# A change to a kernel

A Trainium2 kernel in raw Bass. Each change is traced through the code before it is run; then its result is given, and at the end why.

## The inputs

From the reference program:

~~~python
kernel_name = 'mk_decoder_preln_d1_seqx_r4_f8b758'
~~~

The reference program's inputs, by name, type and shape:

~~~text
x: float32 [16, 128, 256]
ctx_512: float32 [16, 128, 128]
L0_attn_w_qkv: float32 [3072, 256]
L0_attn_w_proj: float32 [256, 1024]
L0_attn_b_proj: float32 [256]
L0_xattn_Wq: float32 [256, 1024]
L0_xattn_Wk: float32 [128, 1024]
L0_xattn_Wv: float32 [128, 1024]
L0_xattn_Wo: float32 [1024, 256]
L0_xattn_bo: float32 [256]
L0_ffn_wi_w: float32 [1024, 256]
L0_ffn_wo_w: float32 [256, 1024]
L0_ffn_lora_As: float32 [8, 16, 256]
L0_ffn_lora_Bs: float32 [8, 1024, 16]
L0_ffn_top_k_indices: int32 [2]
L0_ffn_top_k_values: float32 [2]
~~~

## The kernel

This version passes the check below. Parts that the changes do not touch are left out, as marked.

~~~python
import numpy as np
import concourse.bass as bass
from concourse import mybir
from concourse.alu_op_type import AluOpType as ALU
F32 = mybir.dt.float32
F32R = mybir.dt.float32r
BF16 = mybir.dt.bfloat16
I16 = mybir.dt.int16
I32 = mybir.dt.int32
ACT = mybir.ActivationFunctionType
AX = mybir.AxisListType.X
P = 128
B, NT, D = 16, 128, 256
H, DH = 16, 64
E = H * DH
F = 1024
CTX = 128
RANK = 16
GB = 4
G = B // GB
TOK = GB * NT
KD = D // P
NP = H // 2
NF = F // P
FIX = 4096.0
GROW = 1.0 + 2.0 ** -22
LOW = -(8.0 * FIX - 1.0)
EPS = 1e-5
def sbuf_map(nc):
    state = {"at": (nc.sbuf_base + 63) // 64 * 64}
    def place(name, shape, dtype, at=None):
        nbytes = int(np.prod(shape[1:])) * mybir.dt.size(dtype)
        nbytes = (nbytes + 31) // 32 * 32
        if at is None:
            at = state["at"]
            state["at"] = at + nbytes
        return nc.alloc_sbuf_tensor_at(name, list(shape), dtype, offset=at), at, at + nbytes
    return place, state
def block_index(s):
    return 4 * s if s < 4 else 16 + 2 * (s - 4)
BLOCKS = block_index(8)
def build(nc, x, ctx, w_qkv, w_proj, b_proj, Wq, Wk, Wv, Wo, bo, wi_w, wo_w, lora_As, lora_Bs,
          top_i, top_v, out):
    place, mem = sbuf_map(nc)
    def sb(name, shape, dtype, at=None):
        return place(name, shape, dtype, at)[0]
# ... lines 47 to 50 left out
    wpT_hi = sb("wpT_hi", [P, NP, D], F32R)
    wpT_lo = sb("wpT_lo", [P, NP, D], F32R)
# ... lines 53 to 59 left out
    wo_hi = sb("wo_hi", [P, NP, D], F32R)
    wo_lo = sb("wo_lo", [P, NP, D], F32R)
# ... lines 62 to 67 left out
    v_sb = sb("v_sb", [P, GB, E], F32)
    q_sb = sb("q_sb", [P, 2, TOK], F32)
    k_sb = sb("k_sb", [P, 2, TOK], F32)
    e_sb = sb("e_sb", [P, 8, NT], F32)
    p_int = sb("p_int", [P, 8, NT], I16)
    y_sb = sb("y_sb", [P, 2, TOK], F32)
    aT_sb = sb("aT_sb", [P, 8, NT], F32)
    oT_hi = sb("oT_hi", [P, TOK], F32R)
    oT_lo = sb("oT_lo", [P, TOK], F32R)
    sgn = sb("sgn", [P, 2, TOK], BF16)
    ri = sb("ri", [P, 2, TOK], I16)
    near0 = sb("near0", [P, 2, TOK], F32)
    si = sb("si", [P, 2, TOK], I16)
    oi = sb("oi", [P, TOK], I16)
# ... lines 82 to 90 left out
    sums = sb("sums", [P, 8], F32)
    rsum = sb("rsum", [P, 8], F32)
# ... lines 93 to 123 left out
    banks = [nc.alloc_psum_tensor(f"bank{i}", [P, 512], F32) for i in range(8)]
# ... lines 125 to 127 left out
    t_ps = banks[6]
    o_ps = banks[7]
    one_ps = banks[2]
# ... lines 131 to 134 left out
    def sem(name):
        names.append(name)
        return nc.alloc_semaphore(name)
# ... lines 138 to 143 left out
    b_cT, b_chi, b_clo, b_blk, b_q, b_k, b_v = (
        sem(n) for n in ("b_cT", "b_chi", "b_clo", "b_blk", "b_q", "b_k", "b_v"))
    b_S, b_mx, b_nm, b_e, b_rs, b_p, b_T = (sem(n) for n in ("b_S", "b_mx", "b_nm", "b_e", "b_rs", "b_p", "b_T"))
    b_pT, b_av, b_ohi, b_olo, b_pj = (sem(n) for n in ("b_pT", "b_av", "b_ohi", "b_olo", "b_pj"))
    b_z, b_x = sem("b_z"), sem("b_x")
# ... lines 149 to 154 left out
    ln_bn, ln_mv, ln_xn, ln_T, ln_hi, ln_lo = (sem(n) for n in ("ln_bn", "ln_mv", "ln_xn", "ln_T", "ln_hi", "ln_lo"))
    g_veps = sem("g_veps")
    a_blk, a_sgn, a_ri, a_fx = sem("a_blk"), sem("a_sgn"), sem("a_ri"), sem("a_fx")
    a_S, a_y, a_near, a_si, a_clip, a_e = (sem(n) for n in ("a_S", "a_y", "a_near", "a_si", "a_clip", "a_e"))
    a_rs, a_rsc, a_p, a_T, a_aT = (sem(n) for n in ("a_rs", "a_rsc", "a_p", "a_T", "a_aT"))
    a_av, a_onear, a_oi, a_ohi, a_olo, a_pj = (sem(n) for n in ("a_av", "a_onear", "a_oi", "a_ohi", "a_olo", "a_pj"))
    a_z, a_zn, a_zi, a_zf, a_x = (sem(n) for n in ("a_z", "a_zn", "a_zi", "a_zf", "a_x"))
    def wait(eng, s, value):
        if isinstance(value, int) and value <= 0:
            return
        eng.wait_ge(s, value)
    PREP = []
# ... lines 167 to 172 left out
    B_CHUNKS = [(Wq.rearrange("(t p) e -> p t e", p=P)[:, i, :], wq_hi[:, i, :], wq_lo[:, i, :]) for i in range(KD)]
# ... lines 174 to 176 left out
    C_PREP = [("up", t, kt) for t in (0, 4) for kt in range(KD)] + [("down", t, None) for t in range(0, NF, 2)]
    C_PREP += [("lb1", t, None) for t in (0, 4)] + [("lb2", t, None) for t in (0, 4)] + [("la", 0, None)]
    with nc.Block() as block:
# ... lines 180 to 225 left out
            def inv_std(n):
                wait(pool, ln_mv, n + 1)
                nc.gpsimd.sem_inc(g_tick, 1)
                nc.gpsimd.tensor_scalar(veps[:, :], mv[:, :, 1], EPS, None, ALU.add).then_inc(g_veps, 1)
                wait(pool, g_veps, n + 1)
                nc.gpsimd.tensor_tensor(rstd[:, :], veps[:, :], mhalf[:, :], ALU.pow).then_inc(g_rstd, 1)
            def a_weights(n):
                wait(pool, a_rs, n + 1)
                nc.gpsimd.tensor_tensor(rsc[:, :], rsum[:, :], growth[:, :], ALU.mult).then_inc(a_rsc, 1)
                wait(pool, a_T, n)
                wait(pool, a_rsc, n + 1)
                nc.gpsimd.sem_inc(g_tick, 1)
                for t in range(8):
                    i = nc.gpsimd.tensor_scalar(p_int[:, t, :], e_sb[:, t, :], rsc[:, t:t + 1], -0.5,
                                                ALU.mult, ALU.add)
                i.then_inc(a_p, 1)
            def a_slot(g, s, first=False):
                if not (first and s == 0):
                    a_weights(NP * g + s - 1)
                if s == 2:
                    inv_std(g + 1)
# ... lines 247 to 263 left out
            def b_weights(n):
                wait(pool, b_rs, n + 1)
                wait(pool, b_T, n)
                nc.gpsimd.sem_inc(g_tick, 1)
                for t in range(8):
                    i = nc.gpsimd.tensor_scalar(p_f[:, t, :], e_sb[:, t, :], rsum[:, t:t + 1], 0.0, ALU.mult, ALU.add)
                i.then_inc(b_p, 1)
            def b_slot(g, s, first=False):
                if not (first and s == 0):
                    b_weights(NP * g + s - 1)
                if s == 4:
                    inv_std(G + g + 1)
# ... lines 276 to 292 left out
        def _(pe):
            def split3(out_, w_pair, m_pair, first, last, **kw):
                (wh, wl), (mh, ml) = w_pair, m_pair
                pe.matmul(out_, wl, mh, start=first, stop=False, **kw)
                pe.matmul(out_, wh, ml, start=False, stop=False, **kw)
                return pe.matmul(out_, wh, mh, start=False, stop=last, **kw)
# ... lines 299 to 315 left out
            def normed_T(n, prev_reads):
                wait(pe, ln_xn, n + 1)
                prev_reads()
                for kt in range(KD):
                    for b in range(GB):
                        last = pe.transpose(proj_ps[kt][:, b * P:(b + 1) * P], xn[:, b, kt * P:(kt + 1) * P],
                                            ident[:, :])
                    last.then_inc(ln_T, 1)
# ... lines 324 to 339 left out
            def a_transpose(n):
                wait(pe, a_p, n + 1)
                wait(pe, a_aT, n)
                for t in range(8):
                    last = pe.transpose(t_ps[:, t * 64:(t + 1) * 64].bitcast(BF16),
                                        p_int[:, t, :].bitcast(BF16), ident_b[:, :])
                last.then_inc(a_T, 1)
            def a_attend(n, p, v_count):
                wait(pe, a_aT, n + 1)
                wait(pe, a_fx, v_count)
                wait(pe, a_oi, n)
                for b in range(GB):
                    for hh in range(2):
                        h0 = (2 * p + hh) * DH
                        last = pe.matmul(o_ps[hh * DH:(hh + 1) * DH, b * P:(b + 1) * P], v_sb[:, b, h0:h0 + DH],
                                         aT_sb[:, GB * hh + b, :], start=True, stop=True)
                last.then_inc(a_av, 1)
            def project_out(n, p, ready, done, weights, y_free):
                wait(pe, ready, n + 1)
                if p == 0:
                    wait(pe, *y_free)
                for b in range(GB):
                    first = p == 0 and b % 2 == 0
                    last = split3(y_ps[b // 2][:, (b % 2) * D:(b % 2 + 1) * D],
                                  [t[:, b * P:(b + 1) * P] for t in (oT_hi, oT_lo)],
                                  [w[:, p, :] for w in weights], first, p == NP - 1, skip_group_check=True)
                last.then_inc(done, 1)
            def a_scores(n, s, blk):
                wait(pe, a_fx, blk)
                wait(pe, a_y, 2 * n)
                for b in range(GB):
                    for hh in range(2):
                        last = pe.matmul(s_ps[hh][:, b * P:(b + 1) * P],
                                         q_sb[hh * DH:(hh + 1) * DH, s % 2, b * P:(b + 1) * P],
                                         k_sb[hh * DH:(hh + 1) * DH, s % 2, b * P:(b + 1) * P],
                                         start=True, stop=True)
                        if b == GB - 1:
                            last.then_inc(a_S, 1)
            def a_slot(g, s, first=False, drain=False):
                n = NP * g + s
                base = block_index(s)
                if s > 0 and not drain:
                    a_block(g, base, s * P, True)
                    a_block(g, base + 1, E + s * P, True)
                lag2 = not (first and s < 2) and not (drain and s >= 2)
                if lag2 and (s > 0 or drain):
                    a_transpose(n - 2)
                if not (first and s < 3):
                    p = (s - 3) % NP
                    project_out(n - 3, p, a_olo, a_pj, (wpT_hi, wpT_lo), (a_z, 2 * g))
                if s == 0 and not drain:
                    a_block(g, base, s * P, True)
                    if lag2:
                        a_transpose(n - 2)
                    a_block(g, base + 1, E + s * P, True)
                if lag2:
                    p = (s - 2) % NP
                    gg = g if s >= 2 else g - 1
                    a_attend(n - 2, p, BLOCKS * gg + (block_index(1) + 4 if p < 4 else block_index(3) + 4))
                if s < 4 and not drain:
                    for i in range(2):
                        j = 2 * s + i
                        a_block(g, base + 2 + i, (j % 4, 2 * E + 512 * (j // 4)), False)
                if s == NP - 1:
                    normed_T(g + 1, lambda: wait(pe, a_ri, BLOCKS * (g + 1)))
                if not drain:
                    a_scores(n, s, BLOCKS * g + base + 2)
# ... lines 407 to 413 left out
            def b_block(g, s, what, i=0):
                if what == "q":
                    wait(pe, ln_lo, 2 * (G + g) + 2)
                    if s == 0:
                        wait(pe, b_clo, g + 1)
                    elif s <= 4:
                        wait(pe, b_v, 8 * g + 2 * s)
                    else:
                        wait(pe, b_k, NP * g + s)
                    for kt in range(KD):
                        last = split3(one_ps[:, :], [w[:, kt, s * P:(s + 1) * P] for w in (wq_hi, wq_lo)],
                                      [t[:, kt, :] for t in (xnT_hi, xnT_lo)], kt == 0, kt == KD - 1)
                elif what == "k":
                    if s < 4:
                        wait(pe, b_v, 8 * g + 2 * s + 1)
                    else:
                        wait(pe, b_q, NP * g + s + 1)
                    last = split3(one_ps[:, :], [w[:, s * P:(s + 1) * P] for w in (wk_hi, wk_lo)],
                                  [t[:, :] for t in (cT_hi, cT_lo)], True, True)
                else:
                    if i == 0:
                        wait(pe, b_q, NP * g + s + 1)
                    else:
                        wait(pe, b_k, NP * g + s + 1)
                    b, col = (2 * s + i) % 4, 512 * ((2 * s + i) // 4)
                    last = split3(one_ps[:, :], [t[:, b * P:(b + 1) * P] for t in (cT_hi, cT_lo)],
                                  [w[:, col:col + 512] for w in (wv_hi, wv_lo)], True, True)
                last.then_inc(b_blk, 1)
            def b_transpose(n):
                wait(pe, b_p, n + 1)
                if isinstance(n, int) and n == 0:
                    wait(pe, a_aT, NP * G)
                wait(pe, b_pT, n)
                for hh in range(2):
                    for b in range(GB):
                        last = pe.transpose(pT_ps[hh][:, b * P:(b + 1) * P], p_f[:, GB * hh + b, :], ident[:, :])
                last.then_inc(b_T, 1)
            def b_attend(n, p, v_count):
                wait(pe, b_pT, n + 1)
                wait(pe, b_v, v_count)
                if isinstance(n, int) and n == 0:
                    wait(pe, a_oi, NP * G)
                wait(pe, b_olo, n)
                for b in range(GB):
                    for hh in range(2):
                        h0 = (2 * p + hh) * DH
                        last = pe.matmul(o_ps[hh * DH:(hh + 1) * DH, b * P:(b + 1) * P], v_sb[:, b, h0:h0 + DH],
                                         aT_sb[:, GB * hh + b, :], start=True, stop=True)
                last.then_inc(b_av, 1)
            def b_scores(g, n, s):
                wait(pe, b_q, n + 1)
                wait(pe, b_k, n + 1)
                if isinstance(n, int) and n == 0:
                    wait(pe, a_y, 2 * NP * G)
                wait(pe, b_e, n)
                for b in range(GB):
                    for hh in range(2):
# ... lines 471 to 474 left out
                        if b == GB - 1:
                            last.then_inc(b_S, 1)
            def b_slot(g, s, first=False, drain=False):
                n = NP * g + s
                lag2 = not (first and s < 2) and not (drain and s >= 2)
                if s == 0 and not drain:
                    wait(pe, ld_ctx, 16 * (g + 1))
                    wait(pe, ln_lo, 2 * (G + g) + 1)
                    for b in range(GB):
                        last = pe.transpose(one_ps[:, b * P:(b + 1) * P], ctx_sb[:, b, :], ident[:, :])
                    last.then_inc(b_cT, 1)
                if s > 0 and not drain:
                    b_block(g, s, "q")
                if first and s < 3:
                    a_slot(G, s, drain=True)
                if lag2:
                    if s == 0:
                        wait(pe, ln_lo, 2 * (G + g) + 2)
                    b_transpose(n - 2)
                if s > 0 and s < 4 and not drain:
                    b_block(g, s, "v", 0)
                if not (first and s < 3):
                    project_out(n - 3, (s - 3) % NP, b_olo, b_pj, (wo_hi, wo_lo), (a_z, 2 * G) if first else (b_z, 2 * g))
                if not drain:
                    if s == 0:
                        b_block(g, s, "q")
                        b_block(g, s, "v", 0)
                    b_block(g, s, "k")
                if lag2:
                    p = (s - 2) % NP
                    gg = g if s >= 2 else g - 1
                    b_attend(n - 2, p, 8 * gg + (4 if p < 4 else 8))
                if not drain:
                    if s < 4:
                        b_block(g, s, "v", 1)
                    if s == NP - 1:
                        def free():
                            wait(pe, b_k, n + 1)
                            wait(pe, b_pT, n - 1)
                        normed_T(G + g + 1, free)
                    b_scores(g, n, s)
# ... lines 516 to 520 left out
            for s in range(3):
                b_slot(G, s, drain=True)
            pe.wait_ge(b_x, 2 * G)
            pe.wait_ge(g_lb, 10)
            for n, (what, t, kt) in enumerate(C_PREP):
# ... lines 526 to 541 left out
            def c_slot(g, s, first=False, drain=False):
                n = NF * g + s
                def up():
                    wait(pe, c_r1, n - 3)
                    u = up_ps[s % 4]
                    for kt in range(KD):
                        split3(u[:, :], [w[:, kt, s * P:(s + 1) * P] for w in (wiT_hi, wiT_lo)],
                               [t[:, kt, :] for t in (xnT_hi, xnT_lo)], kt == 0, False)
                    wait(pe, c_tlo, g + 1)
                    pe.matmul(u[:, :], lb1T[:, s * P:(s + 1) * P], lowT[:, :], start=False, stop=True).then_inc(c_u, 1)
# ... lines 552 to 569 left out
                if s == 0 and not drain:
                    wait(pe, ln_lo, 2 * (2 * G + g) + 2)
                    for kt in range(KD):
                        last = split3(low_ps[:, :], [w[:, kt, :] for w in (laT_hi, laT_lo)],
# ... lines 574 to 586 left out
        def _(act):
            for n, (what, t, kt) in enumerate(PREP):
                act.wait_ge(w_T, n + 1)
                dst = wqkvT_hi[:, kt, t * P:t * P + 512] if what == "qkv" else wpT_hi[:, t:t + 2, :].rearrange("p a d -> p (a d)")
                nc.scalar.activation(dst, banks[n % 8][:, :], ACT.Copy,
                                     scale=FIX * GROW if what == "qkv" else 1.0).then_inc(w_hi, 1)
            def xnT_high(n):
                for kt in range(KD):
                    wait(act, ln_T, 2 * n + kt + 1)
                    nc.scalar.copy(xnT_hi[:, kt, :], proj_ps[kt][:, :]).then_inc(ln_hi, 1)
            def sign_of(g, m):
                wait(act, a_blk, BLOCKS * g + m + 1)
                wait(act, a_ri, BLOCKS * g + m - 1)
                nc.scalar.activation(sgn[:, m % 2, :], proj_ps[m % 2][:, :], ACT.Sign).then_inc(a_sgn, 1)
            def a_slot(g, s, first=False, drain=False):
                n = NP * g + s
                base = block_index(s)
                if not drain:
                    if s > 0:
                        sign_of(g, base)
                        sign_of(g, base + 1)
                lag2 = not (first and s < 2) and not (drain and s >= 2)
                if lag2:
                    wait(act, a_T, n - 1)
                    wait(act, a_av, n - 2)
                    nc.scalar.activation(aT_sb[:, :, :].rearrange("p a t -> p (a t)"), t_ps[:, :].bitcast(I16),
                                         ACT.Copy, scale=1.0 / FIX).then_inc(a_aT, 1)
                if not drain and s == 0:
                    sign_of(g, base)
                    sign_of(g, base + 1)
                if (not (first and s == 0)) and not (drain and s >= 1):
                    wait(act, a_p, n - 1)
                    wait(act, a_rs, n - 1)
                    for i in range(2):
                        wait(act, a_clip, 2 * n - 1 + i)
                        for j in range(4):
                            t = 4 * i + j
                            last = nc.scalar.activation(e_sb[:, t, :], si[:, i, j * P:(j + 1) * P], ACT.Exp,
                                                        scale=1.0 / FIX, accum_out=sums[:, t:t + 1])
                        last.then_inc(a_e, 1)
                if not drain:
                    if s < 4:
                        sign_of(g, base + 2)
                        sign_of(g, base + 3)
                if lag2:
                    wait(act, a_oi, n - 1)
                    wait(act, a_pj, n - 2)
                    nc.scalar.copy(oT_hi[:, :], oi[:, :]).then_inc(a_ohi, 1)
                if not drain:
                    if s == NP - 1:
                        xnT_high(g + 1)
                    for i in range(2):
                        wait(act, a_S, 2 * n + i + 1)
                        wait(act, a_si, 2 * n + i - 1)
                        nc.scalar.copy(y_sb[:, i, :], s_ps[i][:, :]).then_inc(a_y, 1)
            xnT_high(0)
            for s in range(NP):
# ... lines 644 to 647 left out
            def b_slot(g, s, first=False, drain=False):
                n = NP * g + s
                lag2 = not (first and s < 2) and not (drain and s >= 2)
                if not drain:
                    if s == 0:
                        wait(act, b_cT, g + 1)
                        nc.scalar.copy(cT_hi[:, :], one_ps[:, :]).then_inc(b_chi, 1)
                    if first and s == 0:
                        a_slot(G, s, drain=True)
                    wait(act, b_S, 2 * n - 2)
                    wait(act, b_blk, BLOCKS * g + block_index(s) + 1)
                    if first and s < 2:
                        wait(act, a_S, 2 * (NP * G + s) - 2)
                    nc.scalar.copy(q_sb[:, s % 2, :], one_ps[:, :]).then_inc(b_q, 1)
                if first and s == 1:
                    a_slot(G, s, drain=True)
                if (not (first and s == 0)) and not (drain and s >= 1):
                    if first and s == 1:
                        wait(act, a_p, NP * G)
                    wait(act, b_p, n - 1)
                    wait(act, b_rs, n - 1)
                    for hh in range(2):
                        wait(act, b_nm, 2 * n - 1 + hh)
                        for t in range(GB * hh, GB * hh + GB):
                            last = nc.scalar.activation(e_sb[:, t, :], s_ps[hh][:, (t % 4) * P:(t % 4 + 1) * P], ACT.Exp,
                                                        bias=neg_max[:, t:t + 1], scale=DH ** -0.5,
                                                        accum_out=sums[:, t:t + 1])
                    last.then_inc(b_e, 1)
                if lag2:
                    wait(act, b_av, n - 1)
                    if first and s == 2:
                        wait(act, a_pj, NP * G)
                    wait(act, b_pj, n - 2)
                    nc.scalar.copy(oT_hi[:, :], o_ps[:, :]).then_inc(b_ohi, 1)
                if s == NP - 1:
                    xnT_high(G + g + 1)
# ... lines 684 to 688 left out
            for s in range(2):
                b_slot(G, s, drain=True)
            act.wait_ge(b_x, 2 * G)
            for n, (what, t, kt) in enumerate(C_PREP):
                act.wait_ge(cw_T, n + 1)
# ... lines 694 to 705 left out
            def c_slot(g, s, first=False, drain=False):
                n = NF * g + s
                if not (first and s < 1) and not (drain and s >= 1):
# ... lines 709 to 713 left out
                    wait(act, c_dn, n - 1)
                    nc.scalar.copy(oT_hi[:, :], hid[:, :]).then_inc(c_ghi, 1)
                if s == NF - 1:
                    xnT_high(2 * G + g + 1)
                if s == 0 and not drain:
                    wait(act, c_t, g + 1)
                    nc.scalar.copy(lowT[:, :], low_ps[0:96, :]).then_inc(c_thi, 1)
            for s in range(NF):
                c_slot(0, s, first=True)
# ... lines 723 to 727 left out
        def _(dve):
            V = nc.vector
            def norm_stats(n, g, batches=range(GB)):
                for b in batches:
                    i = V.bn_stats(bn_st[:, b, :], x_sb[:, bass.ds(g * GB + b, 1), :].rearrange("p a d -> p (a d)"))
                if GB - 1 in batches:
                    i.then_inc(ln_bn, 1)
            def add_rows(gp, j, z, done):
                xx = x_sb[:, bass.ds(gp * GB + 2 * j, 2), :].rearrange("p a d -> p (a d)")
                V.tensor_tensor(xx, xx, z, ALU.add).then_inc(done, 1)
            def norm_moments():
                for b in range(GB):
                    i = V.bn_aggr(mv[:, b, :], bn_st[:, b, :])
                i.then_inc(ln_mv, 1)
            def norm_apply(n, g, T_count, batches=range(GB)):
                wait(dve, T_count[0], T_count[1])
                wait(dve, g_rstd, n + 1)
                for b in batches:
                    i = V.tensor_scalar(xn[:, b, :], x_sb[:, bass.ds(g * GB + b, 1), :].rearrange("p a d -> p (a d)"),
                                        mv[:, b, 0:1], rstd[:, b:b + 1], ALU.subtract, ALU.mult)
                if GB - 1 in batches:
                    i.then_inc(ln_xn, 1)
# ... lines 750 to 756 left out
            for n, (what, t, kt) in enumerate(PREP):
# ... lines 758 to 762 left out
                V.scalar_tensor_tensor(lo, banks[n % 8][:, :], FIX * GROW if what == "qkv" else 1.0,
                                       hi.bitcast(F32), ALU.mult, ALU.subtract).then_inc(w_lo, 1)
            dve.wait_ge(ld_b, 16)
            dve.wait_ge(ld_xr, 48)
            V.tensor_scalar(bias_a[:, :], bias_a[:, :], FIX, None, ALU.mult).then_inc(idb, 1)
            def xnT_low(n):
                for kt in range(KD):
                    wait(dve, ln_hi, 2 * n + kt + 1)
                    V.tensor_tensor(xnT_lo[:, kt, :], proj_ps[kt][:, :], xnT_hi[:, kt, :].bitcast(F32),
                                    ALU.subtract).then_inc(ln_lo, 1)
            def fix_blocks(g, m, dsts, scales):
                for i in range(2):
                    wait(dve, a_sgn, BLOCKS * g + m + i + 1)
                    wait(dve, a_fx, BLOCKS * g + m + i - 1)
                    V.scalar_tensor_tensor(ri[:, i, :], sgn[:, i, :], -0.5, proj_ps[i][:, :],
                                           ALU.mult, ALU.add).then_inc(a_ri, 1)
                for i in range(2):
                    wait(dve, a_ri, BLOCKS * g + m + i + 1)
                    V.tensor_scalar(dsts[i], ri[:, i, :], LOW, scales[i], ALU.max, ALU.mult).then_inc(a_fx, 1)
            def qk(g, s, n):
                wait(dve, a_S, 2 * n - 2)
                m = block_index(s)
                fix_blocks(g, m, (q_sb[:, s % 2, :], k_sb[:, s % 2, :]), (1.0 / (FIX * DH ** 0.5), 1.0))
            def a_out(n):
                wait(dve, a_av, n + 1)
                V.tensor_scalar(near0[:, 0, :], o_ps[:, :], 0.5, -0.5, ALU.min, ALU.max).then_inc(a_onear, 1)
                wait(dve, a_onear, n + 1)
                V.scalar_tensor_tensor(oi[:, :], o_ps[:, :], GROW, near0[:, 0, :], ALU.mult,
                                       ALU.subtract).then_inc(a_oi, 1)
            def y_out(g):
                wait(dve, a_pj, NP * g)
                dve.wait_ge(wb_lo, len(B_CHUNKS))
                bias = bias_a[:, :].rearrange("p (a d) -> p a d", a=1).broadcast_to([P, 2, D])
                for j in range(2):
                    V.tensor_tensor(raw_b[:, j * TOK:(j + 1) * TOK].rearrange("p (a d) -> p a d", a=2),
                                    y_ps[j][:, :].rearrange("p (a d) -> p a d", a=2), bias, ALU.add).then_inc(a_z, 1)
            def fix_y(g, j, part):
                z, near = raw_b[:, j * TOK:(j + 1) * TOK], near0[:, j, :]
                count = 2 * (g - 1) + j + 1
                if part == 0:
                    wait(dve, a_z, count)
                    V.tensor_scalar(near, z, 0.5, -0.5, ALU.min, ALU.max).then_inc(a_zn, 1)
                    wait(dve, a_zn, count)
                    wait(dve, a_zf, count - 1)
                    V.scalar_tensor_tensor(zi[:, :], z, GROW, near, ALU.mult, ALU.subtract).then_inc(a_zi, 1)
                else:
                    wait(dve, a_zi, count)
                    V.tensor_scalar(z, zi[:, :], LOW, 1.0 / FIX, ALU.max, ALU.mult).then_inc(a_zf, 1)
                    wait(dve, a_zf, count)
                    if j == 1:
                        wait(dve, a_x, 2 * g - 1)
                    add_rows(g - 1, j, z, a_x)
            def between_groups(g, s, first, drain):
                if s == 1 and not drain:
                    norm_stats(g + 1, (g + 1) % G)
                if s == 2 and not drain:
                    norm_moments()
                if not first:
                    for slot, j, part in ((3, 0, 0), (4, 0, 1), (6, 1, 0), (7, 1, 1)):
                        if s == slot or drain and s == 2:
                            fix_y(g, j, part)
                if s in (3, 5) and not drain:
                    norm_apply(g + 1, (g + 1) % G, (ln_T, 2 * g + 2), (0, 1) if s == 3 else (2, 3))
            def a_slot(g, s, first=False, drain=False):
                n = NP * g + s
                base = block_index(s)
                lag2 = not (first and s < 2) and not (drain and s >= 2)
                if not drain:
                    if s == 2:
                        wait(dve, ln_bn, g + 2)
                    qk(g, s, n)
                if lag2:
                    a_out(n - 2)
                if (not (first and s == 0)) and not (drain and s >= 1):
                    wait(dve, a_e, 2 * n)
                    wait(dve, a_p, n - 1)
                    V.reciprocal(rsum[:, :], sums[:, :]).then_inc(a_rs, 1)
                if not drain and s < 4:
                    if s == 0 and not first:
                        wait(dve, a_av, NP * g - 4)
                    if s == 2:
                        wait(dve, a_av, NP * g)
                    fix_blocks(g, base + 2, [v_sb[:, j % 4, 512 * (j // 4):512 * (j // 4) + 512]
                                             for j in (2 * s, 2 * s + 1)], (1.0, 1.0))
                if s == 2 and not first:
                    y_out(g)
                if lag2:
                    wait(dve, a_ohi, n - 1)
                    V.tensor_tensor(oT_lo[:, :], oi[:, :], oT_hi[:, :].bitcast(F32), ALU.subtract).then_inc(a_olo, 1)
                if s == NP - 1:
                    xnT_low(g + 1)
                if not drain:
                    for i in range(2):
                        wait(dve, a_y, 2 * n + i + 1)
                        V.tensor_scalar(near0[:, i, :], y_sb[:, i, :], 0.5, -0.5, ALU.min, ALU.max).then_inc(a_near, 1)
                    for i in range(2):
                        wait(dve, a_near, 2 * n + i + 1)
                        V.scalar_tensor_tensor(si[:, i, :], y_sb[:, i, :], GROW, near0[:, i, :], ALU.mult,
                                               ALU.subtract).then_inc(a_si, 1)
                    for i in range(2):
                        wait(dve, a_si, 2 * n + i + 1)
                        V.tensor_scalar(si[:, i, :], si[:, i, :], LOW, None, ALU.max).then_inc(a_clip, 1)
                between_groups(g, s, first, drain)
            xnT_low(0)
            for s in range(NP):
                a_slot(0, s, first=True)
            with dve.Fori(1, G) as g:
                for s in range(NP):
                    a_slot(g, s)
            dve.wait_ge(ld_bb, 16)
            def b_slot(g, s, first=False, drain=False):
                n = NP * g + s
                lag2 = not (first and s < 2) and not (drain and s >= 2)
                if not drain:
                    if s == 0:
                        wait(dve, b_chi, g + 1)
                        V.tensor_tensor(cT_lo[:, :], one_ps[:, :], cT_hi[:, :].bitcast(F32), ALU.subtract).then_inc(b_clo, 1)
                    if s == 4:
                        wait(dve, ln_bn, G + g + 2)
                if first and s < 2:
                    a_slot(G, s, drain=True)
                if first and s == 2:
                    y_out(G)
                if first:
                    for slot, j, part in ((4, 0, 0), (4, 0, 1), (5, 1, 0), (5, 1, 1)):
                        if s == slot:
                            fix_y(G, j, part)
                if (not (first and s == 0)) and not (drain and s >= 1):
                    for hh in range(2):
                        wait(dve, b_S, 2 * n - 1 + hh)
                        half = slice(GB * hh, GB * hh + GB)
                        V.reduce_max(mx[:, half], s_ps[hh][:, :].rearrange("p (a t) -> p a t", a=GB), AX).then_inc(b_mx, 1)
                    for hh in range(2):
                        half = slice(GB * hh, GB * hh + GB)
                        wait(dve, b_mx, 2 * n - 1 + hh)
                        V.tensor_scalar(neg_max[:, half], mx[:, half], -DH ** -0.5, None, ALU.mult).then_inc(b_nm, 1)
                if lag2:
                    wait(dve, b_T, n - 1)
                    if first and s == 2:
                        wait(dve, a_av, NP * G)
                    wait(dve, b_av, n - 2)
                    for hh in range(2):
                        i = V.tensor_copy(aT_sb[:, GB * hh:GB * hh + GB, :].rearrange("p a t -> p (a t)"),
                                          pT_ps[hh][:, :])
                    i.then_inc(b_pT, 1)
                if s == 4 and not drain:
                    norm_moments()
                def v_rows(i):
                    j = 2 * s + i
                    wait(dve, b_blk, BLOCKS * g + block_index(s) + 2 + 2 * i)
                    V.tensor_copy(v_sb[:, j % 4, 512 * (j // 4):512 * (j // 4) + 512], one_ps[:, :]).then_inc(b_v, 1)
                if not drain:
                    av, count = (a_av, NP * G) if first else (b_av, NP * g)
                    if s == 0:
                        wait(dve, av, count - 4)
                    if s == 2:
                        wait(dve, av, count)
                    if s < 4:
                        v_rows(0)
                    if first and s < 2:
                        wait(dve, a_S, 2 * (NP * G + s) - 2)
                    wait(dve, b_S, 2 * n - 2)
                    wait(dve, b_blk, BLOCKS * g + block_index(s) + (3 if s < 4 else 2))
                    V.tensor_copy(k_sb[:, s % 2, :], one_ps[:, :]).then_inc(b_k, 1)
                if (not (first and s == 0)) and not (drain and s >= 1):
                    wait(dve, b_e, n)
                    if first and s == 1:
                        wait(dve, a_p, NP * G)
                    wait(dve, b_p, n - 1)
                    V.reciprocal(rsum[:, :], sums[:, :]).then_inc(b_rs, 1)
                if not drain and s < 4:
                    v_rows(1)
                if lag2:
                    wait(dve, b_ohi, n - 1)
                    V.tensor_tensor(oT_lo[:, :], o_ps[:, :], oT_hi[:, :].bitcast(F32), ALU.subtract).then_inc(b_olo, 1)
                if s == 2 and not first:
                    wait(dve, b_pj, NP * g)
                    bias = bias_b[:, :].rearrange("p (a d) -> p a d", a=1).broadcast_to([P, 2, D])
                    for j in range(2):
                        V.tensor_tensor(near0[:, j, :].rearrange("p (a d) -> p a d", a=2),
                                        y_ps[j][:, :].rearrange("p (a d) -> p a d", a=2), bias, ALU.add).then_inc(b_z, 1)
                    wait(dve, b_z, 2 * g)
                    for j in range(2):
                        add_rows(g - 1, j, near0[:, j, :], b_x)
                if not drain and s == 3:
                    wait(dve, b_x, 2 * g)
                    norm_stats(G + g + 1, (g + 1) % G)
                if not drain and s == 5:
                    norm_apply(G + g + 1, (g + 1) % G, (ln_T, 2 * (G + g) + 2))
                if first and s == 6:
                    wait(dve, a_x, 2 * G)
                if s == NP - 1:
                    xnT_low(G + g + 1)
            for s in range(NP):
                b_slot(0, s, first=True)
            with dve.Fori(1, G) as g:
# ... lines 959 to 962 left out
            dve.wait_ge(ld_top, 16)
            dve.wait_ge(b_x, 2 * G)
            for n, (what, t, kt) in enumerate(C_PREP):
                dve.wait_ge(cw_hi, n + 1)
# ... lines 967 to 982 left out
            def c_slot(g, s, first=False, drain=False):
# ... lines 984 to 991 left out
                if not (first and s < 1) and not (drain and s >= 1):
# ... lines 993 to 997 left out
                    wait(dve, c_ghi, n)
                    V.tensor_tensor(oT_lo[:, :], hid[:, :], oT_hi[:, :].bitcast(F32), ALU.subtract).then_inc(c_glo, 1)
                if not drain and s == 0:
                    wait(dve, c_thi, g + 1)
# ... lines 1002 to 1014 left out
            def c_expert0(g, s, n):
                wait(dve, c_u, n + 1)
                V.tensor_scalar(hid0[:, s % 2, :], up_ps[s % 4][:, :], 0.0, top_sb[:, 0:1], ALU.max,
                                ALU.mult).then_inc(c_g0, 1)
# ... lines 1019 to 1025 left out
INPUTS = ["x", "ctx_512", "L0_attn_w_qkv", "L0_attn_w_proj", "L0_attn_b_proj", "L0_xattn_Wq", "L0_xattn_Wk",
          "L0_xattn_Wv", "L0_xattn_Wo", "L0_xattn_bo", "L0_ffn_wi_w", "L0_ffn_wo_w", "L0_ffn_lora_As",
          "L0_ffn_lora_Bs", "L0_ffn_top_k_indices", "L0_ffn_top_k_values"]
def kernel(**inputs):
# ... lines 1030 to 1033 left out
    for name in INPUTS:
        a = np.ascontiguousarray(inputs[name])
        arrays[f"in_{name}"] = a
        args.append(nc.dram_tensor(f"in_{name}", a.shape, mybir.dt.from_np(a.dtype), kind="ExternalInput").ap())
    out = nc.dram_tensor("out", (B, NT, D), F32, kind="ExternalOutput").ap()
# ... lines 1039 to 1042 left out
~~~

## The check

Each version is built for the chip and then run in the instruction-level simulator with its race detector on. The run must end, and the outputs must be finite and agree with the reference within bounds. A version can fail by a data race, a semaphore race, a deadlock, NaN or inf, wrong values, a read of memory that it has not written, or a refusal by the build. The simulator fills memory that was never written with NaN and refuses most reads of bytes that still belong to an earlier tile.

## Change 1, to the kernel above

~~~diff
--- before.py
+++ after.py
@@ -483,27 +483,45 @@
                     for b in range(GB):
                         last = pe.transpose(one_ps[:, b * P:(b + 1) * P], ctx_sb[:, b, :], ident[:, :])
                     last.then_inc(b_cT, 1)
-                if s > 0 and not drain:
+                def transposes():
+                    if first and s < 2:
+                        a_transpose(NP * G + s - 2)
+                    if lag2:
+                        if s == 0:
+                            wait(pe, ln_lo, 2 * (G + g) + 2)
+                        b_transpose(n - 2)
+                def project():
+                    if first and s < 3:
+                        project_out(NP * G + s - 3, NP + s - 3, a_olo, a_pj, (wpT_hi, wpT_lo), None)
+                    else:
+                        project_out(n - 3, (s - 3) % NP, b_olo, b_pj, (wo_hi, wo_lo),
+                                    (a_z, 2 * G) if first else (b_z, 2 * g))
+                def attend():
+                    if first and s < 2:
+                        a_attend(NP * G + s - 2, NP + s - 2, BLOCKS * (G - 1) + block_index(3) + 4)
+                    if lag2:
+                        p = (s - 2) % NP
+                        gg = g if s >= 2 else g - 1
+                        b_attend(n - 2, p, 8 * gg + (4 if p < 4 else 8))
+                if drain:
+                    transposes()
+                    project()
+                    attend()
+                elif s == 0:
+                    transposes()
                     b_block(g, s, "q")
-                if first and s < 3:
-                    a_slot(G, s, drain=True)
-                if lag2:
-                    if s == 0:
-                        wait(pe, ln_lo, 2 * (G + g) + 2)
-                    b_transpose(n - 2)
-                if s > 0 and s < 4 and not drain:
+                    project()
                     b_block(g, s, "v", 0)
-                if not (first and s < 3):
-                    project_out(n - 3, (s - 3) % NP, b_olo, b_pj, (wo_hi, wo_lo), (a_z, 2 * G) if first else (b_z, 2 * g))
-                if not drain:
-                    if s == 0:
-                        b_block(g, s, "q")
+                    attend()
+                    b_block(g, s, "k")
+                else:
+                    b_block(g, s, "q")
+                    transposes()
+                    if s < 4:
                         b_block(g, s, "v", 0)
+                    project()
                     b_block(g, s, "k")
-                if lag2:
-                    p = (s - 2) % NP
-                    gg = g if s >= 2 else g - 1
-                    b_attend(n - 2, p, 8 * gg + (4 if p < 4 else 8))
+                    attend()
                 if not drain:
                     if s < 4:
                         b_block(g, s, "v", 1)
@@ -789,6 +807,9 @@
                 wait(dve, a_onear, n + 1)
                 V.scalar_tensor_tensor(oi[:, :], o_ps[:, :], GROW, near0[:, 0, :], ALU.mult,
                                        ALU.subtract).then_inc(a_oi, 1)
+            def a_low(n):
+                wait(dve, a_ohi, n + 1)
+                V.tensor_tensor(oT_lo[:, :], oi[:, :], oT_hi[:, :].bitcast(F32), ALU.subtract).then_inc(a_olo, 1)
             def y_out(g):
                 wait(dve, a_pj, NP * g)
                 dve.wait_ge(wb_lo, len(B_CHUNKS))
@@ -847,8 +868,7 @@
                 if s == 2 and not first:
                     y_out(g)
                 if lag2:
-                    wait(dve, a_ohi, n - 1)
-                    V.tensor_tensor(oT_lo[:, :], oi[:, :], oT_hi[:, :].bitcast(F32), ALU.subtract).then_inc(a_olo, 1)
+                    a_low(n - 2)
                 if s == NP - 1:
                     xnT_low(g + 1)
                 if not drain:
@@ -870,6 +890,17 @@
                 for s in range(NP):
                     a_slot(g, s)
             dve.wait_ge(ld_bb, 16)
+            def b_v_rows(g, s, i):
+                j = 2 * s + i
+                wait(dve, b_blk, BLOCKS * g + block_index(s) + 2 + 2 * i)
+                V.tensor_copy(v_sb[:, j % 4, 512 * (j // 4):512 * (j // 4) + 512], one_ps[:, :]).then_inc(b_v, 1)
+            def b_k_rows(g, s):
+                n = NP * g + s
+                if isinstance(n, int) and n < 2:
+                    wait(dve, a_S, 2 * (NP * G + s) - 2)
+                wait(dve, b_S, 2 * n - 2)
+                wait(dve, b_blk, BLOCKS * g + block_index(s) + (3 if s < 4 else 2))
+                V.tensor_copy(k_sb[:, s % 2, :], one_ps[:, :]).then_inc(b_k, 1)
             def b_slot(g, s, first=False, drain=False):
                 n = NP * g + s
                 lag2 = not (first and s < 2) and not (drain and s >= 2)
@@ -879,12 +910,10 @@
                         V.tensor_tensor(cT_lo[:, :], one_ps[:, :], cT_hi[:, :].bitcast(F32), ALU.subtract).then_inc(b_clo, 1)
                     if s == 4:
                         wait(dve, ln_bn, G + g + 2)
-                if first and s < 2:
-                    a_slot(G, s, drain=True)
-                if first and s == 2:
-                    y_out(G)
+                if first and s == 0:
+                    a_slot(G, 0, drain=True)
                 if first:
-                    for slot, j, part in ((4, 0, 0), (4, 0, 1), (5, 1, 0), (5, 1, 1)):
+                    for slot, j, part in ((3, 0, 0), (4, 0, 1), (5, 1, 0), (6, 1, 1)):
                         if s == slot:
                             fix_y(G, j, part)
                 if (not (first and s == 0)) and not (drain and s >= 1):
@@ -896,6 +925,11 @@
                         half = slice(GB * hh, GB * hh + GB)
                         wait(dve, b_mx, 2 * n - 1 + hh)
                         V.tensor_scalar(neg_max[:, half], mx[:, half], -DH ** -0.5, None, ALU.mult).then_inc(b_nm, 1)
+                if first and s == 1:
+                    b_v_rows(g, s, 0)
+                    a_out(NP * G - 1)
+                    b_k_rows(g, s)
+                    a_low(NP * G - 1)
                 if lag2:
                     wait(dve, b_T, n - 1)
                     if first and s == 2:
@@ -907,23 +941,18 @@
                     i.then_inc(b_pT, 1)
                 if s == 4 and not drain:
                     norm_moments()
-                def v_rows(i):
-                    j = 2 * s + i
-                    wait(dve, b_blk, BLOCKS * g + block_index(s) + 2 + 2 * i)
-                    V.tensor_copy(v_sb[:, j % 4, 512 * (j // 4):512 * (j // 4) + 512], one_ps[:, :]).then_inc(b_v, 1)
                 if not drain:
                     av, count = (a_av, NP * G) if first else (b_av, NP * g)
                     if s == 0:
                         wait(dve, av, count - 4)
                     if s == 2:
                         wait(dve, av, count)
-                    if s < 4:
-                        v_rows(0)
-                    if first and s < 2:
-                        wait(dve, a_S, 2 * (NP * G + s) - 2)
-                    wait(dve, b_S, 2 * n - 2)
-                    wait(dve, b_blk, BLOCKS * g + block_index(s) + (3 if s < 4 else 2))
-                    V.tensor_copy(k_sb[:, s % 2, :], one_ps[:, :]).then_inc(b_k, 1)
+                    if s < 4 and not (first and s == 1):
+                        b_v_rows(g, s, 0)
+                    if not (first and s == 1):
+                        b_k_rows(g, s)
+                if first and s == 2:
+                    y_out(G)
                 if (not (first and s == 0)) and not (drain and s >= 1):
                     wait(dve, b_e, n)
                     if first and s == 1:
@@ -931,7 +960,7 @@
                     wait(dve, b_p, n - 1)
                     V.reciprocal(rsum[:, :], sums[:, :]).then_inc(b_rs, 1)
                 if not drain and s < 4:
-                    v_rows(1)
+                    b_v_rows(g, s, 1)
                 if lag2:
                     wait(dve, b_ohi, n - 1)
                     V.tensor_tensor(oT_lo[:, :], o_ps[:, :], oT_hi[:, :].bitcast(F32), ALU.subtract).then_inc(b_olo, 1)
@@ -941,15 +970,18 @@
                     for j in range(2):
                         V.tensor_tensor(near0[:, j, :].rearrange("p (a d) -> p a d", a=2),
                                         y_ps[j][:, :].rearrange("p (a d) -> p a d", a=2), bias, ALU.add).then_inc(b_z, 1)
-                    wait(dve, b_z, 2 * g)
+                if not first:
                     for j in range(2):
-                        add_rows(g - 1, j, near0[:, j, :], b_x)
-                if not drain and s == 3:
-                    wait(dve, b_x, 2 * g)
-                    norm_stats(G + g + 1, (g + 1) % G)
-                if not drain and s == 5:
-                    norm_apply(G + g + 1, (g + 1) % G, (ln_T, 2 * (G + g) + 2))
-                if first and s == 6:
+                        if s == 4 + j or drain and s == 2:
+                            wait(dve, b_z, 2 * g)
+                            if j == 1:
+                                wait(dve, b_x, 2 * g - 1)
+                            add_rows(g - 1, j, near0[:, j, :], b_x)
+                if not drain and s in (1, 3):
+                    norm_stats(G + g + 1, (g + 1) % G, (0, 1) if s == 1 else (2, 3))
+                if not drain and s in (5, 6):
+                    norm_apply(G + g + 1, (g + 1) % G, (ln_T, 2 * (G + g) + 2), (0, 1) if s == 5 else (2, 3))
+                if first and s == 7:
                     wait(dve, a_x, 2 * G)
                 if s == NP - 1:
                     xnT_low(G + g + 1)
~~~

### Trace

1. The diff, hunk by hunk.
- PE `b_slot`: the call `a_slot(G, s, drain=True)` is split into `transposes()`, `project()` and `attend()`, and these are interleaved with the b_block calls. Banks: t_ps, o_ps, y_ps, one_ps, pT_ps. Semaphores: a_T, a_pj, a_av, b_T, b_pj, b_av, b_blk.
- DVE: `a_low(n)` is factored out of a_slot (oT_lo, a_ohi, a_olo).
- DVE: `b_v_rows` and `b_k_rows` become functions (v_sb, k_sb, b_v, b_k).
- DVE `b_slot`: the drain of slot 1 is inlined between the row copies. `y_out(G)` is later in slot 2. The fix_y slots become 3, 4, 5, 6.
- DVE: add_rows for b moves to slots 4 and 5 (drain: 2). norm_stats is split over slots 1 and 3, norm_apply over 5 and 6. The a_x wait moves to slot 7.
- No hunk touches ACT or Pool.

2. Constants: G = 4, NP = 8, so NP * G = 32. `block_index(3) + 4` = 16.
Are the inlined arguments the same as in the old `a_slot(4, s, drain=True)`?
- Transpose: old index n - 2 = 30, 31; new `NP * G + s - 2` = 30, 31.
- Project: old indices 29, 30, 31 with p = (s - 3) % 8 = 5, 6, 7; new `NP + s - 3` = 5, 6, 7. `y_free` is None but unpacked only for p == 0, which never occurs here.
- Attend: old p = 6, 7 with gg = 3; new p = 6, 7 and `BLOCKS * (G - 1) + block_index(3) + 4`. These agree.

3. Semaphore counts as the a phase ends. With the first group lagged by two, attends and a_out ran for indices 0 to 29, so a_av = 30, a_oi = 30, a_aT = 30. a_low also ran for 0 to 29, giving a_olo = 30. The Pool's `a_weights(NP * g + s - 1)` has run to index 30, so a_p = 31.

4. PE in b_slot(0, 0, first=True). The loop that calls it is in left-out lines; the DVE's matching loop, `b_slot(0, s, first=True)`, is printed. After the ctx transposes and b_cT, the branch `elif s == 0` runs:
- `transposes()`: a_transpose(30) waits a_p >= 31 and a_aT >= 30. Both are met, and a_T becomes 31. lag2 is false.
- `b_block(0, 0, "q")`: waits ln_lo >= 10 and b_clo >= 1. The DVE gives b_clo after ACT's b_chi, at the head of both slots, so this is met. b_blk gets its first increment.
- `project()`: project_out(29, 5) waits a_olo >= 30, already met. a_pj becomes 30.
- `b_block(0, 0, "v", 0)`: waits b_q, NP*0 + 0 + 1 = 1.
- `attend()`: a_attend(30), which would take a_av to 31.

Formerly a_attend(30) came inside `a_slot(G, s, drain=True)`, ahead of every b_block of slot 0. Now the b_q >= 1 wait stands in front of it.

5. Who raises b_q? The only printed increment is ACT's `nc.scalar.copy(q_sb[:, s % 2, :], one_ps[:, :]).then_inc(b_q, 1)`. In ACT's slot 0 the text before it is:
`if first and s == 0: a_slot(G, s, drain=True)`.
So ACT must leave the a drain slot before it issues that copy. Can it?

6. ACT a_slot(4, 0, drain=True), n = 32. lag2 is true, since `drain and s >= 2` is false.
- aT_sb copy: waits a_T >= 31 (met by step 4) and a_av >= 30 (met). a_aT = 31.
- Exponentials: wait a_p >= 31, a_rs >= 31, a_clip >= 63 and 64. All come from slot (3, 7) or earlier and do not need the stalled PE work. The s_ps scores of index 31 were issued on PE in the a phase.
- Then `wait(act, a_oi, n - 1)`, a_oi >= 31. It holds 30. The wait on a_pj >= 30 after it would be met.
Hence ACT stands at a_oi >= 31, with the q_sb copy still behind it.

7. Who gives the 31st a_oi? DVE, in b_slot(0, 0, first=True), does cT_lo and then `a_slot(G, 0, drain=True)`. In it `a_out(30)` begins with `wait(dve, a_av, n + 1)`, which is a_av >= 31. The qk call is skipped by drain. No earlier DVE instruction or other engine makes the 31st a_oi increment.

8. The 31st a_av comes only from a_attend(30) on PE; b_attend increments b_av instead. PE has stopped at b_q >= 1. The cycle is:
- PE: b_q >= 1, needs ACT's q_sb copy.
- ACT: a_oi >= 31, needs DVE's a_out(30).
- DVE: a_av >= 31, needs PE's a_attend(30), queued behind the b_q wait.
Could PE go past a wait? The Trainium skill's TensorE page allows only LDWEIGHTS to be pulled ahead and keeps MATMULs in program order, so a_attend's completion cannot precede the v matmuls. A semaphore wait in the instruction stream must be met before what follows.
Could an off-by-one open it? b_q starts the b phase at 0, and b_scores waits `b_q, n + 1`, which fits one increment per slot starting from zero.

9. Does something else fail sooner? The new q block writes one_ps, already read by ACT (b_chi) and by DVE (b_clo) under its own wait. project_out(29) reads oT_hi and oT_lo of index 29; the next oT_hi write waits a_pj >= 30. a_transpose(30) overwrites t_ps after a_aT >= 30. No unordered pair shows before the stop.

10. Remaining hunks, briefly. Slot 1 in DVE supplies v rows, then a_out(31), then k rows. PE there has v0, project, k, attend, so a_attend(31) follows the k block, which waits b_v >= 3; b_v_rows precedes a_out(31), so this ordering closes. `add_rows` for j = 1 waits `b_x, 2 * g - 1`, and norm_stats at slots 1 and 3 reads group (g + 1) % G, while the pending update is of group g - 1 (group 3 for g = 0): different rows for G = 4. fix_y part 0 in slot 3 follows y_out in slot 2 and waits a_z. None of these is reached in the failing run. The body of b_scores is partly left out, but the cycle does not involve it.

11. Weighing. The three-engine cycle in slot 0 of the first b group holds on every schedule, because each wait is fixed in its engine's program order and no printed line breaks it. Nothing earlier is seen to race. The forecast is a deadlock at the handover from the a phase to the b phase.

Verdict before the run: it deadlocks (chance of passing: 3 in 100).

### Result

The version deadlocked.

~~~text
DeadlockException: Deadlock detected!
simulate(): machine quiescent with 14 timeline(s) still parked — deadlock:
  Core 0: DVE waits for PE, PE waits for ACT, ACT waits for DVE.
  The program has branches, so an instruction said to be still to come may never run.
  Core 0: DVE is stuck at I-5771 (TensorScalarPtr, kernel.py:806): a_av (Sem182) is 30 and must be >= 31. PE I-1954 (Matmult, kernel.py:354) would add 1, but comes 11 instructions after I-1941, where PE is stuck; 1 more instruction would add to it.
  Core 0: PE is stuck at I-1941 (Matmult, kernel.py:296): b_q (Sem121) is 0 and must be >= 1. ACT I-4278 (TensorCopy, kernel.py:679) would add 1, but comes 3 instructions after I-4274, where ACT is stuck; 15 more instructions would add to it.
  Core 0: ACT is stuck at I-4274 (EventSemaphore, just before kernel.py:652): a_oi (Sem184) is 30 and must be >= 31. DVE I-5773 (TensorScalarPtr, kernel.py:808) would 
~~~

## Trying a fix

Step 8 found this cycle: DVE at I-5771 has a_av 30 of 31, PE at I-1941 b_q 0 of 1, ACT at I-4274 a_oi 30 of 31, its line cut. Moving attend() ahead of the first v block breaks it, keeping the interleaving.

~~~diff
--- before.py
+++ after.py
@@ -512,6 +512,6 @@
                     b_block(g, s, "q")
                     project()
+                    attend()
                     b_block(g, s, "v", 0)
-                    attend()
                     b_block(g, s, "k")
                 else:
~~~

a_attend(30) now needs only a_aT 31, a_oi 30 and old v rows, so a_av reaches 31, then a_oi 31 and b_q 1. In later groups b_attend needs b_pT n - 1, which DVE gives before its v rows. Slot 0 writes columns 0 to 511 of v_sb, while pair 6 reads from 768. The remaining risk is a second fault in the moved norm or fix_y work, which the deadlock hid; left-out aliases could matter there. A pass is likely. Chance of passing: 85 in 100.

The patched version passed the check.

The pass confirms that moving `attend()` breaks the cycle; the patched version was not run on a chip. The patch cures the fault, giving up the first v block ahead of the attend in slot 0 of every b group, though only the first group's a_attend(30) was stuck behind it. Issuing ACT's q_sb copy before its a_oi wait would be another place to mend. The moved DVE hunks passed together; none was run alone.

## Why change 1 failed

The rule comes from the code and the message: each engine meets its waits in program order, so a drain instruction must not stand behind a wait whose giver first needs that drain's result. Before the change, PE's `a_slot(G, s, drain=True)` kept the attend ahead of every b_block of slot 0. A chip would hang too: the Trainium skill's page on debugging hangs lists unsatisfiable semaphore waits as a cause.

The trace in hindsight. The forecast was right, and steps 4 to 8 decided it. Step 4 noted that PE's calling loop is left out, and the message confirms that the slot is reached. The result settles step 8's question whether PE could get past. Step 10's checks of later slots were not reached by the failing run. The patched version keeps the shifted fix_y and the split norm_stats and passed, so those hunks held together in that run.

To carry over. When one engine's drain work is interleaved with the next phase's blocks, list each wait newly placed ahead of a drain instruction, and check that the engine raising it does not first wait, directly or through another engine, for that drain's result. Here the path was indirect: ACT waited for a_oi from DVE, and DVE waited for a_av from the attend.
